# A change to a kernel

A Trainium2 kernel in raw Bass. Each change is traced through the code before it is run; then its result is given, and at the end why.

## The inputs

From the reference program:

~~~python
kernel_name = 'mk_adaln_d2_jaxref_r4_bd8e20'
~~~

The reference program's inputs, by name, type and shape:

~~~text
L0_attn_x: float32 [4, 1024, 256]
L0_attn_Wq: float32 [256, 256]
L0_attn_bq: float32 [256]
L0_attn_Wk: float32 [256, 256]
L0_attn_bk: float32 [256]
L0_attn_Wv: float32 [256, 256]
L0_attn_bv: float32 [256]
L0_attn_Wbeta: float32 [16, 256]
L0_attn_bbeta: float32 [16]
L0_attn_Wo: float32 [256, 256]
L0_attn_bo: float32 [256]
L0_attn_wq_conv: float32 [256, 4]
L0_attn_bq_conv: float32 [256]
L0_attn_wk_conv: float32 [256, 4]
L0_attn_bk_conv: float32 [256]
L0_attn_wv_conv: float32 [256, 4]
L0_attn_bv_conv: float32 [256]
L0_attn_norm_w: float32 [16]
L0_ffn_router_w: float32 [256, 16]
L0_ffn_wg_r: float32 [16, 256, 64]
L0_ffn_wu_r: float32 [16, 256, 64]
L0_ffn_wd_r: float32 [16, 64, 256]
L0_ffn_wg_s: float32 [2, 256, 128]
L0_ffn_wu_s: float32 [2, 256, 128]
L0_ffn_wd_s: float32 [2, 128, 256]
L0_c: float32 [4, 256]
L0_wmod: float32 [256, 1536]
L1_attn_W_in: float32 [256, 256]
L1_attn_b_in: float32 [256]
L1_attn_W_qkva: float32 [2048, 256]
L1_attn_b_qkva: float32 [2048]
L1_attn_W_y: float32 [256, 512]
L1_attn_b_y: float32 [256]
L1_attn_W_out: float32 [256, 256]
L1_attn_b_out: float32 [256]
L1_attn_h0_re: float32 [8, 32, 32]
L1_attn_h0_im: float32 [8, 32, 32]
L1_ffn_uzman_embeddings: float32 [8, 256]
L1_ffn_W1: float32 [8, 256, 1024]
L1_ffn_b1: float32 [8, 1024]
L1_ffn_W2: float32 [8, 1024, 256]
L1_ffn_b2: float32 [8, 256]
L1_ffn_onbellek_durumu: float32 [8]
L1_c: float32 [4, 256]
L1_wmod: float32 [256, 1536]
~~~

## The kernel

This version passes the check below. Parts that the changes do not touch are left out, as marked.

~~~python
from contextlib import ExitStack
import numpy as np
import concourse.bass as bass
from concourse import mybir
F32 = mybir.dt.float32
I32 = mybir.dt.int32
U32 = mybir.dt.uint32
ALU = mybir.AluOpType
ACT = mybir.ActivationFunctionType
AX = mybir.AxisListType
P = 128
B, L, D = 4, 1024, 256
KC = D // P
SEG = 128
NSEG = L // SEG
NT = B * SEG
H0, HD0, TAPS = 16, 16, 4
PAST = TAPS - 1
HC = P // HD0
E0, MID0, SHARED0 = 16, 64, 256
TILES0 = (E0 * MID0 + SHARED0) // P
SHARED_TILES = SHARED0 // P
# ... lines 23 to 25 left out
HG = 2
HP = 4
LEVELS = 7
INNER = 5
STEPS = LEVELS + 1
BLK = 32
# ... lines 32 to 34 left out
REGION = B * L + T1
TILES1 = (2 * B * L + E1 * (T1 - 1)) // T1
SLOT = 1024
SLOTS = 5
UP0_AT, DOWN0_AT = 0, TILES0 // 2
V_AT = DOWN0_AT + len(DOWN0)
QKA_AT = V_AT + 1
Y_AT = QKA_AT + 3
EXPERT_AT = Y_AT + 1
EXPERT_LOADS = [(w, e, half) for e in range(E1) for w in range(2) for half in range(2)]
LOADS = EXPERT_AT + len(EXPERT_LOADS)
STRIDE = 4096
CH = 32
ARENA = 22528
NCH = SEG // CH
SUB_STEPS = (1, 11, 15, 18, 20, 22, 24, 26, 27, 30)
GRAM_BANKS = [(4, 5, 0, 1), (2, 3, 6, 7)]
COLS = {}
def column_layout():
    at = 0
    for name, n in (("bqkv", 6), ("bqkv_conv", 6), ("w_conv", 24), ("norm_w", 1), ("bbeta", 1),
                    ("b_in", 2), ("b_qka", 12), ("b_y", 2), ("b1", E1 * HT1)):
        COLS[name] = (at, n)
        at += n
    return at
NCOLS = column_layout()
CONSTS = {}
def const_layout():
    at = 0
    for name, n in (("ident", P), ("ones16", P), ("ones", P), ("head_of", HP), ("rev16", 16), ("rev8", 8),
                    ("up8", 8), ("masks", LEVELS * 64), ("sel", ROUTED0 * P)):
        CONSTS[name] = (at, n)
        at += n
    return at
NCONST = const_layout()
ROWS = {"bo": (0, D), "b_out": (D, D), "b_v": (2 * D, 512), "cache": (2 * D + 512, E1)}
NROWS = 2 * D + 512 + E1
class Signal:
    def __init__(self, handle, stride):
        self.handle, self.stride, self.count = handle, stride, 0
def build(nc, ins, out):
    with ExitStack() as ctx:
        def sb(name, shape, dt=F32):
            return ctx.enter_context(nc.sbuf_tensor(name, shape, dt))
# ... lines 79 to 94 left out
        before = sb("before", [P, P])
# ... lines 96 to 107 left out
        def col(name, i=0):
            return cols[:, COLS[name][0] + i:COLS[name][0] + i + 1]
        def const(name):
            a, n = CONSTS[name]
            if a > CONSTS["masks"][0]:
                a -= LEVELS * 64
            return consts[:, a:a + n]
        def row(name):
            a, n = ROWS[name]
            return rows[:, a:a + n]
        ident = const("ident")
        sel = const("sel")[0:E0].rearrange("p (c j) -> p c j", c=ROUTED0)
        X = sb("X", [P, B, D])
# ... lines 121 to 130 left out
        VK = sb("VK", [P, 2, B, D])
        Kp = sb("Kp", [P, KC, B, P])
        NA = sb("NA", [P, 2, H0, B, CH])
# ... lines 134 to 143 left out
        def carve(offset, shape):
            n = int(np.prod(shape[1:]))
            flat = arena[0:shape[0], offset:offset + n]
            assert offset + n <= ARENA, (offset, n)
            names = "abcdef"[:len(shape) - 1]
            view = flat if len(shape) == 2 else flat.rearrange(
                f"p ({' '.join(names)}) -> p {' '.join(names)}",
                **{k: v for k, v in zip(names, shape[1:])})
            return view, offset + n
# ... lines 153 to 165 left out
        XX, _ = carve(14000, [P, 2, NCH, H0, HD0])
        WT, _ = carve(16048, [P, KC, NCH, SEG])
# ... lines 168 to 188 left out
        def level_table(hg, lev, r=slice(0, 2)):
            n = NT >> lev
            return TTs[hg][:, r] if lev == 0 else wide_T[:, r, NT - 2 * n:NT - n]
# ... lines 192 to 218 left out
        bank = [ctx.enter_context(nc.psum_tensor(f"bank{i}", [P, 512], F32)) for i in range(8)]
        signals = []
        def signal(name, stride=STRIDE):
            s = Signal(ctx.enter_context(nc.semaphore(name)), stride)
            signals.append(s)
            return s
# ... lines 225 to 232 left out
        started = signal("started")
        seg_open = signal("seg_open")
        passed = signal("passed")
        x_in = signal("x_in", 16)
        x_next_in = signal("x_next_in", 32)
        x_out = signal("x_out", 16)
# ... lines 239 to 245 left out
        ln_var_ok = signal("ln_var_ok")
        xn_ok = signal("xn_ok")
        px_free = signal("px_free")
        conv_ok = signal("conv_ok")
# ... lines 250 to 261 left out
        x_done = signal("x_done")
# ... lines 263 to 318 left out
        o_sq = signal("o_sq")
        ot_ok = signal("ot_ok")
        exp_ok = signal("exp_ok")
        sg_ok = signal("sg_ok")
# ... lines 323 to 353 left out
        def up(s, who=None):
            s.count += 1
            if who is not None:
                last[who] = s
            return s.handle, 1
        def up16(s):
            s.count += 16
            return s.handle, 16
        def top_up(eng, mine):
            for s in mine:
                assert s.count <= s.stride
                if s.count < s.stride:
                    eng.sem_inc(s.handle, s.stride - s.count)
                s.count = 0
        def turns(turn):
            turn(-1, False, True)
            for seg in range(NSEG - 1):
                turn(seg, True, True)
            turn(NSEG - 1, True, False)
        n_d = nc.dram_tensor("n_d", (NCH, CH, H0 * B, CH), F32, kind="Internal").ap()
        u_d = nc.dram_tensor("u_d", (2, H0 * B, 2, CH, CH), F32, kind="Internal").ap()
        h_d = nc.dram_tensor("h_d", (E1 * REGION + T1, D), F32, kind="Internal").ap()
        y_d = nc.dram_tensor("y_d", (TILES1 * T1, D), F32, kind="Internal").ap()
        x_d = nc.dram_tensor("x_d", (NSEG, P, B, D), F32, kind="Internal").ap()
        x_seg = ins["x"].rearrange("b (s p) d -> s p b d", p=SEG)
        out_seg = out.rearrange("b (s p) d -> s p b d", p=SEG)
        block = ctx.enter_context(nc.Block())
        TABLES = [(w_qkv, "w_qkv"), (w_beta, "w_beta"), (w_o, "w_o"), (w_router, "w_router"), (w_in, "w_in"),
                  (w_out, "w_out"), (w_emb, "w_emb"),
                  (cols, "cols"), (c_cols, "c_cols")]
        wmod = [arena[:, 12288 + i * KC * 1536:12288 + (i + 1) * KC * 1536].rearrange("p (k n) -> p k n", k=KC)
                for i in range(2)]
        masks = arena[:, 9216:9216 + LEVELS * 64]
        apart = arena[:, 4608:4608 + P].bitcast(I32)
        counting = arena[:, 5120:5120 + TILES1].bitcast(I32)
        @block.sync
        def _(sp):
            for t, name in TABLES:
                sp.dma_start(t[:], ins[name]).then_inc(tables_in.handle, 16)
            sp.dma_start(rows[:, :], ins["rows"].partition_broadcast(P)).then_inc(tables_in.handle, 16)
            m0, m1 = CONSTS["masks"][0], CONSTS["sel"][0]
            sp.dma_start(consts[:, 0:m0], ins["consts"][:, 0:m0]).then_inc(tables_in.handle, 16)
            sp.dma_start(consts[:, m0:], ins["consts"][:, m1:]).then_inc(tables_in.handle, 16)
            sp.dma_start(masks, ins["consts"][:, m0:m1]).then_inc(tables_in.handle, 16)
            for i in range(2):
                sp.dma_start(wmod[i], ins["wmod"][i]).then_inc(tables_in.handle, 16)
            for g in range(HG):
                for b in range(B):
                    sp.dma_start(H3[:, g, b, 1:3], ins["h0"][:, g]).then_inc(tables_in.handle, 16)
            def turn(seg, rest, nxt):
                def at(s, k):
                    return s.handle, (seg + 1) * s.stride + k
                sp.wait_ge(started.handle, (seg + 1) * 4 + 4)
                sp.sem_inc(seg_open.handle, 1)
                def load_next():
                    src = x_seg[bass.ds(seg + 2, 1)] if rest else x_seg[1:2]
                    sp.dma_start(X_next, src.rearrange("a p b d -> (a p) b d")).then_inc(*up16(x_next_in))
                if not rest:
                    sp.dma_start(X_next, x_seg[0:1].rearrange("a p b d -> (a p) b d")).then_inc(*up16(x_next_in))
                    sp.wait_ge(*at(xn_ok, 1))
                    load_next()
                def load(n):
                    if n >= SLOTS:
                        was = n - SLOTS
                        if was < DOWN0_AT:
                            free = at(up_mm, 2 * was + 2)
                        elif was < V_AT:
                            d = was - DOWN0_AT
                            free = at(down0_used, d + 1) if d + 1 < len(DOWN0) else at(res, 4)
                        elif was < QKA_AT:
                            free = at(v_mm, B)
                        elif was < Y_AT:
                            free = at(plane_mm, 4 * (was - QKA_AT + 1))
                        else:
                            free = at(y3_mm, KC)
                        sp.wait_ge(*free)
                    sp.dma_start(ring[:, n % SLOTS, :], ins["w_ring"][n]).then_inc(*up16(ring_in[n % SLOTS]))
                if rest:
                    here = x_seg[bass.ds(seg, 1)] if nxt else x_seg[NSEG - 1:NSEG]
                    sp.wait_ge(x_out.handle, (seg + 1) * x_out.stride)
                    sp.dma_start(X[:, :, :], here.rearrange("a p b d -> (a p) b d")).then_inc(*up16(x_in))
                    for n in range(SLOTS):
                        load(n)
                if nxt:
                    sp.wait_ge(*at(na_ok, 16))
                    sp.dma_start(n_d.rearrange("c s g t -> (c s) (g t)"),
                                 NA[:, 0].rearrange("p h b t -> p (h b t)")).then_inc(*up16(n_out))
                    sp.wait_ge(*at(n_out, 16))
                    for half in range(2):
                        src = n_d[2 * half:2 * half + 2].rearrange("c s g t -> g (c s) t")
                        sp.dma_start(Nsub[64 * half:64 * half + 64].rearrange("p c s t -> p (c s) t"), src)\
                            .then_inc(*up16(n_in))
                if rest:
                    for n in range(SLOTS, EXPERT_AT):
                        load(n)
                if nxt:
                    sp.wait_ge(*at(sub_ok, 1))
                    sp.dma_start(u_d.rearrange("a g c s t -> (a g) (c s t)"),
                                 Usub.rearrange("p c s t -> p (c s t)")).then_inc(*up16(u_out))
                    sp.wait_ge(*at(u_out, 16))
                    for c in range(NCH):
                        src = u_d[c // 2, :, c % 2].rearrange("g s t -> s g t")
                        sp.dma_start(NA[CH * c:CH * c + CH, 0].rearrange("p h b t -> p (h b) t"), src)\
                            .then_inc(*up16(u_in))
                if rest:
                    if nxt:
                        sp.wait_ge(*at(y3_mm, KC))
                        sp.wait_ge(*at(state_ok, HG))
                        load_next()
                    sp.wait_ge(*at(x_done, 6))
                    there = x_d[bass.ds(seg, 1)] if nxt else x_d[NSEG - 1:NSEG]
                    sp.dma_start(there.rearrange("a p b d -> (a p) b d"), X[:, :, :]).then_inc(*up16(x_out))
                    if nxt:
                        sp.wait_ge(*at(x_next_in, 16))
                sp.sem_inc(passed.handle, 1)
                top_up(sp, [x_in, x_next_in, x_out, n_out, n_in, u_out, u_in, *ring_in])
            turns(turn)
            TURNS = NSEG + 1
            sp.wait_ge(started.handle, 4 * TURNS + 4)
            sp.wait_ge(plan_ok.handle, 1)
            for e in range(E1):
                r = sp.value_load(pad_i[0:1, e:e + 1], min_val=0, max_val=E1 * REGION - T1)
                sp.dma_start(h_d[bass.ds(r, T1)].rearrange("(j p) d -> p j d", p=P), zeros).then_inc(*up16(zero_out))
            sp.dma_start(h_d[E1 * REGION:].rearrange("(j p) d -> p j d", p=P), zeros).then_inc(*up16(zero_out))
            def load_w1(i):
                e = sp.value_load(plan_i[0:1, 0, i:i + 1], min_val=0, max_val=E1 - 1)
                both = ins["w_ring"][bass.ds(e * 4 + EXPERT_AT, 2)]
                sp.dma_start(w1[:, i % 2], both.rearrange("n p c -> p n c")).then_inc(*up16(w1_in[i % 2]))
                sp.dma_start(b1[:, i % 2], ins["cols"][:, bass.ds(e * HT1 + COLS["b1"][0], HT1)])\
                    .then_inc(*up16(w1_in[i % 2]))
            def load_w2(i):
                e = sp.value_load(plan_i[0:1, 0, i:i + 1], min_val=0, max_val=E1 - 1)
                both = ins["w_ring"][bass.ds(e * 4 + EXPERT_AT + 2, 2)]
                sp.dma_start(w2[:, i % 2], both.rearrange("n p c -> p n c")).then_inc(*up16(w2_in[i % 2]))
                sp.dma_start(b2[:, i % 2], ins["b2"][bass.ds(e, 1)].rearrange("a d -> (a d)").partition_broadcast(P))\
                    .then_inc(*up16(w2_in[i % 2]))
            def load_rows(i):
                r = sp.value_load(plan_i[0:1, 1, i:i + 1], min_val=0, max_val=E1 * REGION)
                sp.dma_start(h_rows[:, i % 2], h_d[bass.ds(r, T1)].rearrange("(j p) d -> p j d", p=P))\
                    .then_inc(*up16(rows_in[i % 2]))
            def store_rows(i):
                sp.dma_start(y_d[i * T1:(i + 1) * T1].rearrange("(j p) d -> p j d", p=P), y_rows[:, i % 2])\
                    .then_inc(*up16(y_out[i % 2]))
            for i in range(2):
                load_w1(i)
            sp.wait_ge(h_out.handle, NSEG * h_out.stride)
            sp.wait_ge(zero_out.handle, 16 * (E1 + 1))
            for i in range(2):
                load_rows(i)
            for i in range(2):
                load_w2(i)
            for i in range(TILES1):
                if i + 2 < TILES1:
                    sp.wait_ge(turned.handle, i + 1)
                    load_rows(i + 2)
                    sp.wait_ge(hid1_ok.handle, 4 * (i + 1))
                    load_w1(i + 2)
                if i:
                    sp.wait_ge(y_ok.handle, i)
                    if i + 1 < TILES1:
                        load_w2(i + 1)
                    store_rows(i - 1)
            sp.wait_ge(y_ok.handle, TILES1)
            store_rows(TILES1 - 1)
            sp.wait_ge(x_out.handle, TURNS * x_out.stride)
            for s in range(3):
                sp.dma_start(x_of[:, s], x_d[s]).then_inc(*up16(x_back[s]))
            for s in range(NSEG):
                sp.wait_ge(mixed_ok.handle, s + 1)
                sp.dma_start(out_seg[s], mixed[:, s % 3]).then_inc(*up16(mixed_out[s % 3]))
                if s + 3 < NSEG:
                    sp.dma_start(x_of[:, s % 3], x_d[s + 3]).then_inc(*up16(x_back[s % 3]))
            for s in range(3):
                sp.wait_ge(mixed_out[s].handle, 16 * len(range(s, NSEG, 3)))
        @block.scalar
        def _(act):
            me = "act"
            NTAB = 16 * (len(TABLES) + 6 + HG * B)
            act.wait_ge(tables_in.handle, NTAB)
            act.activation(silu_c[:, :, :, :].rearrange("p a k b -> p (a k b)"),
                           c_cols[:, :, :, :].rearrange("p a k b -> p (a k b)"), ACT.Silu).then_inc(silu_done.handle, 1)
            act.wait_ge(emb_sum.handle, 1)
            act.activation(emb_rnorm[:, :], bank[1][:, 0:E1], ACT.Sqrt).then_inc(emb_root.handle, 1)
            act.wait_ge(emb_root.handle, 1)
            act.sem_inc(started.handle, 1)
            def turn(seg, rest, nxt):
                def at(s, k):
                    return s.handle, (seg + 1) * s.stride + k
                def settle():
                    s = last[me]
                    act.wait_ge(s.handle, (seg + 1) * s.stride + s.count)
                act.wait_ge(seg_open.handle, seg + 2)
                def norm_root(n):
                    act.wait_ge(*at(ln_var_ok, n + 1))
                    act.activation(ln_std[:, :], ln_var[:, :], ACT.Sqrt).then_inc(*up(ln_root, me))
                def norm_modulate(n, blk, which):
                    act.wait_ge(*at(ln_tr, n + 1))
                    for k in range(KC):
                        for b in range(B):
                            ins_ = act.activation(hT[:, k, b, :], bank[k][:, b * SEG:(b + 1) * SEG], ACT.Identity,
                                                  bias=shift_scale[:, blk, which, k, b:b + 1],
                                                  scale=shift_scale[:, blk, which + 1, k, b:b + 1])
                    ins_.then_inc(*up(hT_ok, me))
                def layer_norm(n, blk, which):
                    norm_root(n)
                    norm_modulate(n, blk, which)
                def delta_state():
                    act.wait_ge(*at(tx_mm, 1))
                    for j in range(NCH):
                        act.activation(XX[:, :, j].rearrange("p x h e -> p h x e"),
                                       bank[4 + j][:, :].rearrange("p (h x e) -> p h x e", h=H0, x=2), ACT.Copy)\
                            .then_inc(*up(xx_ok, me))
                    for k in range(KC):
                        act.wait_ge(*at(wt_mm, k + 1))
                        act.activation(WT[:, k].rearrange("p j t -> p (j t)"), bank[6 + k][:, :], ACT.Copy)\
                            .then_inc(*up(wt_ok, me))
                def delta_out():
                    act.wait_ge(*at(az_mm, 1))
                    for k in range(KC):
                        act.activation(Osq[:, k].rearrange("p b h e -> p (b h e)"), bank[4 + k][:, :], ACT.Square)\
                            .then_inc(*up(o_sq, me))
                    act.wait_ge(*at(o_var, 1))
                    act.activation(o_sum[:, 2], o_sum[:, 1], ACT.Sqrt).then_inc(*up(root, me))
                    for k in range(KC):
                        act.wait_ge(*at(ot_mm, k + 1))
                        act.activation(oT[:, k].rearrange("p b t -> p (b t)"), bank[2 + k][:, :], ACT.Copy)\
                            .then_inc(*up(ot_ok, me))
                if rest:
                    norm_root(0)
                if nxt:
                    if not rest:
                        layer_norm(0, 0, 0)
                    for z in range(3):
                        for k in range(KC):
                            n = z * KC + k
                            act.wait_ge(*at(proj, n + 1))
# ... lines 590 to 639 left out
                    def mag_sqrt(hg):
                        act.wait_ge(*at(mag_ok, hg + 1))
                        act.activation(t2[:, 0], t1[:, 0], ACT.Sqrt).then_inc(*up(mag_root, me))
# ... lines 643 to 716 left out
                top_up(act, [ln_root, hT_ok, px_ok, beta_ok, root, sq_ok, par_ok, k_tok_ok, v_tok_ok,
                             kpT_ok, xx_ok, wt_ok, o_sq, ot_ok, exp_ok, sg_ok, u_ok, plane_ok, mag_root,
                             hx_ok, laid, y2_ok, kt_ok, y3_ok, h_tok_ok, rt_root, rt_exp])
                act.sem_inc(started.handle, 1)
            turns(turn)
            for i in range(TILES1):
# ... lines 723 to 732 left out
        def _(dve):
            me = "dve"
            NTAB = 16 * (len(TABLES) + 6 + HG * B)
            steps = [0]
            def once(ins_):
                steps[0] += 1
                ins_.then_inc(mod_rows_taken.handle, 1)
                dve.wait_ge(mod_rows_taken.handle, steps[0])
# ... lines 741 to 762 left out
            once(dve.reciprocal(emb_rnorm[:, :], emb_rnorm[:, :]))
            dve.sem_inc(mod_cols.handle, 1)
            half_t = arena[:, 8192:8192 + 512]
            for i in range(8):
# ... lines 767 to 791 left out
            once(dve.tensor_copy(next_row[:, :], region[:, :]))
            dve.sem_inc(started.handle, 1)
            def turn(seg, rest, nxt):
                def at(s, k):
                    return s.handle, (seg + 1) * s.stride + k
                def settle():
                    s = last[me]
                    dve.wait_ge(s.handle, (seg + 1) * s.stride + s.count)
                def step(ins_):
                    ins_.then_inc(*up(dve_step, me))
                    settle()
                def norm_sums(n, rows_=X):
                    if rows_ is not X:
                        dve.wait_ge(*at(x_next_in, 16 if n in (0, 3) else 32))
                    if me in last:
                        settle()
                    for b in range(B):
                        ins_ = dve.bn_stats(ln_stats[:, b, :], rows_[:, b, :])
                    step(ins_)
                    dve.sem_inc(passed.handle, 1)
                    for b in range(B):
                        ins_ = dve.bn_aggr(ln_mv[:, b, :], ln_stats[:, b, :])
                    step(ins_)
                    dve.tensor_scalar(ln_var[:, :], ln_mv[:, :, 1], 1e-5, None, ALU.add).then_inc(*up(ln_var_ok, me))
                def norm_rows(n, rows_=X):
                    dve.wait_ge(*at(ln_root, n + 1))
                    step(dve.reciprocal(ln_rstd[:, :], ln_std[:, :]))
                    for b in range(B):
                        ins_ = dve.tensor_scalar(xn[:, b, :], rows_[:, b, :], ln_mv[:, b, 0:1], ln_rstd[:, b:b + 1],
                                                 ALU.subtract, ALU.mult)
                    ins_.then_inc(*up(xn_ok, me))
                def layer_norm(n, rows_=X):
                    norm_sums(n, rows_)
                    norm_rows(n, rows_)
                def residual(n, banks, blk, which, bias):
                    for j in range(2):
                        two = slice(2 * j, 2 * j + 2)
                        dve.wait_ge(*at(res, 2 * n + j + 1))
                        y = bank[banks[j]][:, :].rearrange("p (b d) -> p b d", b=2)
                        g = gates[:, blk, which, two]
                        if bias is None:
                            step(dve.tensor_tensor(xn[:, two], y, g, ALU.mult))
                        else:
                            step(dve.tensor_tensor(xn[:, two], y, row(bias).unsqueeze(1).to_broadcast([P, 2, D]),
                                                   ALU.add))
                            step(dve.tensor_tensor(xn[:, two], xn[:, two], g, ALU.mult))
                        dve.tensor_tensor(X[:, two], X[:, two], xn[:, two], ALU.add).then_inc(*up(x_done, me))
                dve.wait_ge(seg_open.handle, seg + 2)
                def flat4(v):
                    return v.rearrange("p k b h -> p (k b h)")
                def substitute(first, end):
                    for t in range(first, end):
                        part = sub_prod[:, :, 0:t * t].rearrange("p c (j s) -> p c j s", s=t)
                        step(dve.tensor_tensor(part, Usub[:, :, 0:t, 0:t],
                                               Nsub[:, :, t, 0:t].unsqueeze(2).to_broadcast([P, 2, t, t]), ALU.mult))
                        step(dve.tensor_reduce(Usub[:, :, 0:t, t], part, AX.X, ALU.add))
                def chunk(c):
                    q = slice(CH * c, CH * c + CH)
                    for k in range(KC):
                        dve.wait_ge(*at(ws_mm, KC * c + k + 1))
                        dve.tensor_tensor(Zc[q, k].rearrange("p j (h e) -> p j h e", e=HD0),
                                          XX[q, 0, :, k * HC:(k + 1) * HC],
                                          bank[2 + k][q, :].rearrange("p (j h e) -> p j h e", j=NCH, e=HD0), ALU.subtract)\
                           .then_inc(*up(z_ok, me))
                    for k in range(KC):
                        dve.wait_ge(*at(su_mm, KC * c + k + 1))
                        step(dve.tensor_tensor(S_add[:, k], bank[6 + k][:, :].rearrange("p (b j) -> p b j", b=B),
                                               const("ones16").unsqueeze(1).to_broadcast([P, B, P]), ALU.mult))
                        dve.tensor_tensor(S0[:, k], S0[:, k], S_add[:, k], ALU.add).then_inc(*up(s_ok, me))
                def delta_out():
                    dve.wait_ge(*at(o_sq, KC))
                    rq = flat4(norms[:, 1])
                    total, var, root_, f = [flat4(o_sum[:, i]) for i in range(4)]
                    step(dve.tensor_reduce(total, Osq.rearrange("p k b h e -> p (k b h) e"), AX.X, ALU.add))
                    step(dve.tensor_tensor(f, rq, rq, ALU.mult))
                    step(dve.tensor_tensor(total, total, f, ALU.mult))
                    dve.tensor_scalar(var, total, 1.0 / HD0, 1e-6, ALU.mult, ALU.add).then_inc(*up(o_var, me))
                    dve.wait_ge(*at(root, 2))
                    step(dve.reciprocal(f, root_))
                    step(dve.tensor_tensor(f, f, rq, ALU.mult))
                    for k in range(KC):
                        dve.tensor_tensor(On[:, k].rearrange("p b h e -> p (b h) e"),
                                          bank[4 + k][:, :].rearrange("p (g e) -> p g e", e=HD0),
                                          o_sum[:, 3, k].rearrange("p b h -> p (b h)").unsqueeze(2)
                                          .to_broadcast([P, B * HC, HD0]), ALU.mult).then_inc(*up(on_ok, me))
                if nxt:
                    if not rest:
                        layer_norm(0, X_next)
                if rest:
                    dve.wait_ge(*at(x_in, 16))
                    residual(0, (0, 1), 0, 0, "bo")
                    layer_norm(0)
                if nxt:
                    for z in range(3):
# ... lines 886 to 902 left out
                        for k in range(KC):
                            n = z * KC + k
                            dve.tensor_copy(past[:, n], PX[:, k, :, SEG:]).then_inc(*up(px_free, me))
                        dve.sem_inc(*up(conv_ok))
                    dve.wait_ge(*at(root, 1))
                    every = norms[:, :, :, :, :].rearrange("p z k b h -> p (z k b h)")
# ... lines 909 to 930 left out
                if rest:
                    def wide(v, n):
                        return v.unsqueeze(2).to_broadcast([P, B, n])
                    def pick(best, hot, scores, tie, rev, s1, s2, m):
                        n = rev.shape[-1]
                        step(dve.tensor_reduce(best, scores, AX.X, ALU.max))
                        step(dve.tensor_tensor(s1, scores, wide(best, n), ALU.is_equal))
                        if tie is not None:
                            step(dve.tensor_scalar(s1, s1, 1e30, -1e30, ALU.mult, ALU.add))
                            step(dve.tensor_tensor(s1, s1, tie, ALU.add))
                            step(dve.tensor_reduce(m, s1, AX.X, ALU.max))
                            step(dve.tensor_tensor(s1, s1, wide(m, n), ALU.is_equal))
                        step(dve.tensor_tensor(s2, s1, rev.unsqueeze(1).to_broadcast([P, B, n]), ALU.mult))
                        step(dve.tensor_reduce(m, s2, AX.X, ALU.max))
                        step(dve.tensor_tensor(hot, s2, wide(m, n), ALU.is_equal))
                    def hidden_tile(i):
                        h = hid0[:, i].rearrange("p b t -> p (b t)")
                        dve.wait_ge(*at(sg_ok, i + 1))
                        dve.wait_ge(*at(up_mm, i + 1))
                        ins_ = dve.tensor_tensor(h, sg0[:, i % 2].rearrange("p b t -> p (b t)"),
                                                 bank[3 * (i % 2) + 1][:, :], ALU.mult)
                        if i >= SHARED_TILES:
                            step(ins_)
                            ins_ = dve.tensor_tensor(h, h, bank[3 * (i % 2) + 2][:, :], ALU.mult)
                        ins_.then_inc(*up(hid0_ok, me))
# ... lines 956 to 979 left out
                    if nxt:
                        dve.wait_ge(*at(n_in, n_in.stride))
                    for i in range(SHARED_TILES, TILES0):
                        hidden_tile(i)
# ... lines 984 to 989 left out
                    if nxt:
                        substitute(SUB_STEPS[-1], CH)
                        dve.sem_inc(*up(sub_ok))
                    def values():
                        for b in range(B):
                            dve.wait_ge(*at(v_mm, b + 1))
                            step(dve.tensor_tensor(V3[:, b, :, 1:3, :].rearrange("p h r e -> p h (r e)"),
                                                   bank[4 + b][:, :].rearrange("p (h j) -> p h j", h=H1),
                                                   row("b_v").rearrange("p (h j) -> p h j", h=H1), ALU.add))
                            dve.tensor_scalar(V3[:, b, :, 0, :], V3[:, b, :, 2, :], -1.0, None, ALU.mult)\
                               .then_inc(*up(v3_ok, me))
                    flat = "p r b t -> p r (b t)"
                    def twice(v):
                        return v.unsqueeze(1).to_broadcast([P, 2, v.shape[-1]])
# ... lines 1004 to 1033 left out
                    for hg in range(HG):
# ... lines 1035 to 1059 left out
                        else:
                            dve.wait_ge(*at(zeroed, 1))
                        dve.sem_inc(passed.handle, 1)
                        take_scores(hg, 0)
                        settle()
                        for lev in range(LEVELS):
# ... lines 1066 to 1073 left out
                            def over(v):
                                return v.unsqueeze(1).unsqueeze(3).to_broadcast([P, 2, B * nb, m])
                            def tmp(t):
                                return t[:, :, 0:NT // 2].rearrange("p r (n m) -> p r n m", m=m)
# ... lines 1078 to 1087 left out
                            if lev == 0:
                                dve.wait_ge(*at(plane_ok, 6 * hg + 6))
                                dve.sem_inc(passed.handle, 1)
                            dve.tensor_tensor(tmp(u1), kk, over(Ta[:, 0]), ALU.mult).then_inc(*up(dve_step, me))
                            dve.tensor_tensor(tmp(u2), kk, over(Ta[:, 1]), ALU.mult).then_inc(*up(dve_step, me))
# ... lines 1093 to 1095 left out
                            dve.wait_ge(*at(scored, STEPS * hg + lev + 2))
                            dve.sem_inc(passed.handle, 1)
                            step(dve.tensor_tensor(q_hi, tmp(t1), tmp(t2), ALU.add))
                            dve.tensor_scalar(q_lo[:, 0], q_hi[:, 1], -1.0, None, ALU.mult).then_inc(*up(q_ready, me))
# ... lines 1100 to 1126 left out
                    def flat2(v):
                        return v.rearrange("p b e -> p (b e)")
# ... lines 1129 to 1134 left out
                    step(dve.tensor_tensor(rt[:, 11], rt[:, 7], rt[:, 9], ALU.add))
                    dve.sem_inc(*up(hot_ok))
                    dve.tensor_tensor(rs[:, 10], rs[:, 7], rs[:, 6], ALU.subtract).then_inc(*up(rt_gap, me))
                    dve.wait_ge(*at(rank_mm, 1))
# ... lines 1139 to 1145 left out
                    dve.tensor_copy(pos_now[:, :], pos.rearrange("p k b -> p (k b)")).then_inc(*up(pos_ok, me))
                    this = slice(NSEG - 1, NSEG) if not nxt else bass.ds(seg, 1)
                    step(dve.tensor_copy(where[:, this].rearrange("p s k b -> p (s k b)"), pos.rearrange("p k b -> p (k b)")))
                    dve.wait_ge(*at(rt_exp, 1))
# ... lines 1150 to 1158 left out
                if nxt and not rest:
                    dve.wait_ge(*at(n_in, n_in.stride))
                    substitute(1, CH)
                    dve.sem_inc(*up(sub_ok))
                    layer_norm(1, X_next)
                    for c in range(NCH):
                        chunk(c)
                    delta_out()
                settle()
                top_up(dve, [dve_step, ln_var_ok, xn_ok, px_free, conv_ok, kp_ok, na_ok, sub_ok, z_ok, s_ok, o_var, on_ok,
                             logit_sub, comb_ok, comb_copied, hid0_ok, x_done, mag_ok, v3_ok, a_ok,
                             q_ready, masked, state_ok, hsq_ok, rt_var, rt_gap, hot_ok,
                             pos_ok, k_ready])
                dve.sem_inc(started.handle, 1)
            turns(turn)
            planned = [0]
            def plan_step(ins_):
                planned[0] += 1
                ins_.then_inc(dve_step.handle, 1)
                dve.wait_ge(dve_step.handle, (NSEG + 1) * dve_step.stride + planned[0])
            dve.wait_ge(started.handle, 4 * (NSEG + 1) + 4)
            plan_step(dve.memset(zeros, 0.0))
# ... lines 1181 to 1222 left out
            def columns(i):
                dve.wait_ge(turned.handle, i + 1)
                if i >= 2:
                    dve.wait_ge(h1_mm.handle, 4 * (i - 1))
                dve.tensor_copy(h_cols[:, i % 2].rearrange("p k t -> p (k t)"), bank[6 + i % 2][:, :]).then_inc(*up(cols_ok))
# ... lines 1228 to 1240 left out
                    dve.wait_ge(mixed_out[s % 3].handle, 16 * (s // 3))
                m = mixed[:, s % 3]
                for b in range(B):
                    ins_ = dve.tensor_scalar(m[:, b], y_of[:, s % 3, 0, b], share[:, s, 0, b:b + 1], None, ALU.mult)
                plan_step(ins_)
                for b in range(B):
                    ins_ = dve.scalar_tensor_tensor(m[:, b], y_of[:, s % 3, 1, b], share[:, s, 1, b:b + 1], m[:, b],
                                                    ALU.mult, ALU.add)
                plan_step(ins_)
                plan_step(dve.tensor_tensor(m, m, gates[:, 1, 1], ALU.mult))
                dve.wait_ge(x_back[s % 3].handle, 16 * (s // 3 + 1))
                dve.tensor_tensor(m, m, x_of[:, s % 3], ALU.add).then_inc(*up(mixed_ok))
        @block.gpsimd
        def _(pool):
            me = "pool"
            pool.iota(apart, [[1, P]], base=0, channel_multiplier=-1).then_inc(numbered.handle, 1)
            pool.iota(counting, [[1, TILES1]], base=0, channel_multiplier=0).then_inc(numbered.handle, 1)
            for c in range(NCH):
                pool.wait_ge(numbered.handle, 2 + c)
                pool.iota(near[CH * c:CH * c + CH, :], [[1, CH]], base=0, channel_multiplier=-1).then_inc(numbered.handle, 1)
            pool.sem_inc(started.handle, 1)
            def turn(seg, rest, nxt):
                def at(s, k):
                    return s.handle, (seg + 1) * s.stride + k
                def settle():
                    s = last[me]
                    pool.wait_ge(s.handle, (seg + 1) * s.stride + s.count)
                if rest:
                    pool.wait_ge(*(at(sub_ok, 1) if nxt else at(ln_var_ok, 2)))
                    pool.sem_inc(passed.handle, 1)
                    pool.memset(near_score.rearrange("p h b r t -> p (h b r t)"), 0.0).then_inc(*up(zeroed, me))
                    pool.memset(Hx[:, :, :, :, :].rearrange("p b r h j -> p (b r h j)"), 0.0).then_inc(*up(zeroed, me))
                    pool.memset(score[:, :, :, :, :].rearrange("p h b r t -> p (h b r t)"), 0.0).then_inc(*up(zeroed, me))
                    settle()
                    pool.wait_ge(*at(h_tok_ok, 2))
                    pool.wait_ge(*at(pos_ok, 1))
                    pool.sem_inc(passed.handle, 1)
                    for k in range(2):
                        for b in range(B):
                            spot = bass.IndirectOffsetOnAxis(ap=pos_now[:, k * B + b:k * B + b + 1], axis=0)
                            pool.indirect_dma_start(out=h_d, out_offset=spot, in_=h_tok[:, b, :], in_offset=None)\
                                .then_inc(h_out.handle, 16)
                    pool.wait_ge(h_out.handle, (seg + 1) * h_out.stride)
                else:
                    pool.wait_ge(seg_open.handle, seg + 2)
                pool.sem_inc(passed.handle, 1)
                top_up(pool, [zeroed])
                pool.sem_inc(started.handle, 1)
            turns(turn)
            pool.wait_ge(spots_ok.handle, 1)
            for s in range(2):
                pool.wait_ge(y_out[s].handle, 16 * len(range(s, TILES1, 2)))
            for s in range(NSEG):
                if s >= 3:
                    pool.wait_ge(mixed_ok.handle, s - 2)
                for k in range(2):
                    for b in range(B):
                        spot = bass.IndirectOffsetOnAxis(ap=y_at[:, s, k, b:b + 1], axis=0)
                        pool.indirect_dma_start(out=y_of[:, s % 3, k, b], out_offset=None, in_=y_d, in_offset=spot)\
                            .then_inc(*up16(y_back[s % 3]))
        @block.tensor
        def _(pe):
            NTAB = 16 * (len(TABLES) + 6 + HG * B)
            mm = pe.matmul
            pe.wait_ge(tables_in.handle, NTAB)
            pe.wait_ge(emb_sq.handle, 2)
            esq = arena[:, 4096:4096 + KC * E1].rearrange("p (k e) -> p k e", k=KC)
            for k in range(KC):
                i_ = mm(bank[1][:, 0:E1], const("ones"), esq[:, k], start=(k == 0), stop=(k == KC - 1))
            i_.then_inc(emb_sum.handle, 1)
            for blk in range(2):
                for w, src in enumerate((0, 1, 3, 4)):
                    for kc in range(KC):
                        at_ = ((blk * 4 + w) * KC + kc) * B
                        for k in range(KC):
                            i_ = mm(bank[0][:, at_:at_ + B], wmod[blk][:, k, src * D + kc * P:src * D + kc * P + P],
                                    silu_c[:, blk, k, :], start=(k == 0), stop=(k == KC - 1))
            i_.then_inc(mod_cols.handle, 1)
            pe.wait_ge(mod_cols.handle, 2)
            c_wide = arena[:, 0:2 * KC * B * P].rearrange("p (a k b j) -> p a k b j", a=2, k=KC, b=B)
            for i in range(8):
                blk, g = i // 4, (i // 2) % 2
                for j in range(2):
                    b = 2 * (i % 2) + j
                    for k in range(KC):
                        src = (2 + 3 * g) * D
                        i_ = mm(bank[i][:, j * D:(j + 1) * D], c_wide[:, blk, k, b], wmod[blk][:, k, src:src + D],
                                start=(k == 0), stop=(k == KC - 1))
                i_.then_inc(mod_rows.handle, 1)
            pe.sem_inc(started.handle, 1)
            def turn(seg, rest, nxt):
                def at(s, k):
                    return s.handle, (seg + 1) * s.stride + k
                def rhs(t, k):
                    return t[:, k].rearrange("p b t -> p (b t)")
                def turn_rows(n):
                    pe.wait_ge(*at(xn_ok, n + 1))
                    for k in range(KC):
                        for b in range(B):
                            i_ = pe.transpose(bank[k][:, b * SEG:(b + 1) * SEG], xn[:, b, k * P:(k + 1) * P], ident)
                    i_.then_inc(*up(ln_tr))
                def layer_norm(n):
                    turn_rows(n)
                    pe.wait_ge(*at(hT_ok, n + 1))
                def channels(dst, w, cols_, src, n=KC):
                    for k in range(n):
                        i_ = mm(dst, w[:, k, cols_], rhs(src, k), start=(k == 0), stop=(k == n - 1))
                    return i_
                def tokens(banks, src, w):
                    for j in range(2):
                        for i in range(2):
                            for k in range(KC):
                                i_ = mm(bank[banks[j]][:, i * D:(i + 1) * D], src[:, k, 2 * j + i, :], w[:, k, :],
                                        start=(k == 0), stop=(k == KC - 1))
                        i_.then_inc(*up(res))
                def delta_inputs():
# ... lines 1357 to 1403 left out
                    for k in range(KC):
                        pe.wait_ge(*at(kpT_ok, 1 if k == 0 else KC))
                        if k:
                            pe.wait_ge(*at(v_tok_ok, 2))
                        pe.sem_inc(passed.handle, 1)
                        for b in range(B):
                            for c in range(NCH):
# ... lines 1411 to 1420 left out
                def delta_solve():
                    pe.wait_ge(*at(u_in, u_in.stride))
                    pe.wait_ge(*at(v_tok_ok, 2))
                    if rest:
                        pe.wait_ge(*at(state_ok, HG))
                        pe.wait_ge(*at(y2_ok, 2 * HG))
                    pe.sem_inc(passed.handle, 1)
                    for h in range(H0):
                        for b in range(B):
# ... lines 1430 to 1435 left out
                        pe.wait_ge(*at(xx_ok, NCH))
                        for j in range(NCH):
                            i_ = pe.transpose(bank[6 + k][:, j * SEG:(j + 1) * SEG],
                                              XX[:, 1, j, k * HC:(k + 1) * HC].rearrange("p h e -> p (h e)"), ident)
                        i_.then_inc(*up(wt_mm))
                def delta_chunks():
                    if rest:
                        pe.wait_ge(*at(h_tok_ok, 2))
                    for c in range(NCH):
                        q = slice(CH * c, CH * c + CH)
                        for k in range(KC):
                            pe.wait_ge(*at(wt_ok, KC))
                            if c:
                                pe.wait_ge(*at(s_ok, KC * (c - 1) + k + 1))
                            for j in range(NCH):
                                i_ = mm(bank[2 + k][q, j * P:(j + 1) * P], WT[:, k, j, q], S0[:, k, (j - c) % B, :],
                                        start=True, stop=True)
                            i_.then_inc(*up(ws_mm))
                        for k in range(KC):
                            for b in range(B):
                                mm(bank[4 + k][q, b * P:(b + 1) * P], Qc[:, k, b, q], S0[:, k, b, :],
                                   start=(b == 0), stop=False, skip_group_check=True)
                        for k in range(KC):
                            pe.wait_ge(*at(z_ok, KC * c + k + 1))
                            for b in range(B):
                                i_ = mm(bank[6 + k][:, b * P:(b + 1) * P], Kp[q, k, b, :], Zc[q, k, (b + c) % NCH, :],
                                        start=True, stop=True)
                            i_.then_inc(*up(su_mm))
                    for k in range(KC):
                        for b in range(B):
                            for h in range(HC):
                                e = slice(HD0 * h, HD0 * (h + 1))
                                for c in range(NCH):
                                    q = slice(CH * c, CH * c + CH)
                                    i_ = mm(bank[4 + k][q, b * P + HD0 * h:b * P + HD0 * (h + 1)], NA[q, 1, k * HC + h, b, :],
                                            Zc[q, k, (b + c) % NCH, e], start=False, stop=True, skip_group_check=True)
                    i_.then_inc(*up(az_mm))
                def delta_out():
                    for k in range(KC):
                        pe.wait_ge(*at(on_ok, k + 1))
                        for b in range(B):
                            i_ = pe.transpose(bank[2 + k][:, b * SEG:(b + 1) * SEG],
                                              On[:, k, b].rearrange("p h e -> p (h e)"), ident)
                        i_.then_inc(*up(ot_mm))
                pe.wait_ge(seg_open.handle, seg + 2)
                if rest:
                    tokens((0, 1), oT, w_o)
                if nxt:
                    if not rest:
                        layer_norm(0)
                    delta_inputs()
                if rest:
                    if nxt:
                        pe.wait_ge(*at(na_ok, 16))
                    else:
                        pe.wait_ge(*at(x_done, 2))
                    layer_norm(0)
                    for b in range(B):
                        for k in range(KC):
                            i_ = mm(bank[7][:, b * E0:(b + 1) * E0], hT[:, k, b, :], w_router[:, k, :],
                                    start=(k == 0), stop=(k == KC - 1))
                    i_.then_inc(*up(router))
                    def slot(n):
                        pe.wait_ge(*at(ring_in[n % SLOTS], 16 * (n // SLOTS + 1)))
                        return ring[:, n % SLOTS, :]
                    def spread(i):
                        mm(bank[3 * (i % 2) + 2][:, :], sel[:, i - SHARED_TILES, :], combT[:, :, :].rearrange("e b t -> e (b t)"),
                           start=True, stop=True).then_inc(*up(up_mm))
                    def turn_weights(n, src, width):
                        for b in range(B):
                            i_ = pe.transpose(bank[6][0:width, b * SEG:(b + 1) * SEG], src[:, b, :], ident)
                        i_.then_inc(*up(comb_tr))
                    for i in range(TILES0):
                        if i % 2 == 0:
                            both = slot(UP0_AT + i // 2).rearrange("p (g k c) -> p g k c", g=2, k=KC)
                        if i == SHARED_TILES + 2:
                            pe.wait_ge(*at(comb_ok, 1))
                            turn_weights(0, lg[:, 9], E0)
                            pe.wait_ge(*at(comb_copied, 1))
                            spread(i - 2)
                            spread(i - 1)
                        if i >= 2:
                            pe.wait_ge(*at(sg_ok, i - 1))
                            pe.wait_ge(*at(hid0_ok, i - 1))
                        c = slice((i % 2) * P, (i % 2 + 1) * P)
                        channels(bank[3 * (i % 2)][:, :], both[:, 0], c, hT).then_inc(*up(gate_mm))
                        i_ = channels(bank[3 * (i % 2) + 1][:, :], both[:, 1], c, hT)
                        if i < SHARED_TILES:
                            i_.then_inc(*up(up_mm))
                        elif i >= SHARED_TILES + 2:
                            spread(i)
# ... lines 1527 to 1553 left out
                    for hg in range(HG):
                        Q3, K2 = Q3s[hg], K2s[hg]
                        for k in range(STEPS):
# ... lines 1557 to 1569 left out
                            pe.wait_ge(*at(q_ready, hg * (STEPS + 1) + k + 1))
                            pe.sem_inc(passed.handle, 1)
                            for b in range(B):
                                for r in range(2):
# ... lines 1574 to 1673 left out
                else:
                    pe.wait_ge(*at(rank_mm, 1))
                pe.sem_inc(passed.handle, 1)
                top_up(pe, [ln_tr, proj, beta_mm, k_tok_mm, v_tok_mm, kpT_mm, gram_mm, tx_mm, wt_mm, ws_mm, su_mm, az_mm, ot_mm, nrm, res, router, comb_tr, gate_mm, up_mm, down0_used, u_mm, plane_mm, v_mm,
                            scored, y_mm, kt_mm, r_mm, y3_mm, h_tok_mm, rank_mm])
                pe.sem_inc(started.handle, 1)
            turns(turn)
            def turn_tile(i):
                pe.wait_ge(rows_in[i % 2].handle, 16 * (i // 2 + 1))
                if i >= 2:
                    pe.wait_ge(cols_ok.handle, i - 1)
                for k in range(KC):
                    for j in range(2):
                        i_ = pe.transpose(bank[6 + i % 2][:, k * T1 + j * P:k * T1 + (j + 1) * P],
                                          h_rows[:, i % 2, j, k * P:(k + 1) * P], ident)
                i_.then_inc(*up(turned))
            def hidden(i):
                pe.wait_ge(w1_in[i % 2].handle, 32 * (i // 2 + 1))
                pe.wait_ge(cols_ok.handle, i + 1)
                for t in range(HT1):
                    if i and t % 2 == 0:
                        pe.wait_ge(hid1_ok.handle, 4 * (i - 1) + t // 2 + 1)
                    for k in range(KC):
                        at_ = k * SLOT // KC + t % 4 * P
                        i_ = mm(bank[t // 2][:, (t % 2) * T1:(t % 2 + 1) * T1], w1[:, i % 2, t // 4, at_:at_ + P], h_cols[:, i % 2, k],
                                start=(k == 0), stop=(k == KC - 1))
                    if t % 2:
                        i_.then_inc(*up(h1_mm))
# ... lines 1702 to 1718 left out
INPUTS = {"x": (B, L + SEG, D), "w_qkv": (P, KC, 3 * D), "w_beta": (P, KC, H0), "w_o": (P, KC, D),
# ... lines 1720 to 1722 left out
def constants():
    t = np.zeros((P, NCONST), np.float32)
    def put(name, v):
        a, n = CONSTS[name]
        t[:v.shape[0], a:a + n] = v
# ... lines 1728 to 1732 left out
    put("rev16", np.tile(16.0 - np.arange(16), (P, 1)))
    put("rev8", np.tile(8.0 - np.arange(8), (P, 1)))
    put("up8", np.tile(1.0 + np.arange(8), (P, 1)))
# ... lines 1736 to 1745 left out
def kernel(**inputs):
# ... lines 1747 to 1749 left out
    def chunks(w):
        return w.reshape(-1, P, w.shape[-1]).transpose(1, 0, 2)
    def column(v):
        return v.reshape(-1, P).T
    def planes(w):
        v = w.reshape(HG, P, 4, 2, *w.shape[1:])
        return np.stack([v[g, :, c, r] for g in range(HG) for c in (3, 0, 1) for r in range(2)])
# ... lines 1757 to 1764 left out
    cols_ += [np.tile(a["L0_attn_norm_w"], P // HD0)[:, None], bbeta, column(a["L1_attn_b_in"]),
              planes(b_qkva).T, column(a["L1_attn_b_y"]), column(a["L1_ffn_b1"].reshape(-1))]
    h0 = np.stack([a["L1_attn_h0_re"], a["L1_attn_h0_im"]], 2).reshape(HG, P, 2, HD1).transpose(1, 0, 2, 3)
    def hidden_columns(shared, routed):
        both = [w.transpose(1, 0, 2).reshape(D, -1) for w in (shared, routed)]
        return np.concatenate(both, 1)
# ... lines 1771 to 1801 left out
    ins = {k: nc.dram_tensor(f"in_{k}", v.shape, mybir.dt.from_np(v.dtype), kind="ExternalInput").ap()
           for k, v in arrays.items()}
    out = nc.dram_tensor("out_x", (B, L, D), F32, kind="ExternalOutput").ap()
# ... lines 1805 to 1809 left out
~~~

## The check

Each version is built for the chip and then run in the instruction-level simulator with its race detector on. The run must end, and the outputs must be finite and agree with the reference within bounds. A version can fail by a data race, a semaphore race, a deadlock, NaN or inf, wrong values, a read of memory that it has not written, or a refusal by the build. The simulator fills memory that was never written with NaN and refuses most reads of bytes that still belong to an earlier tile. The race detector takes semaphore waits and drains, with what follows from them, as order. Queue order serves between TensorE's matmuls and transposes, except in the row-tile case below; on another engine it does not order a compute instruction's write after an earlier compute instruction's read, whatever the distance. It also counts as data races, when nothing orders them, two engines on one PSUM bank and 32-partition quadrant, reads included; two matmuls from different row tiles of one tiling mode into one bank and quadrant; and two Pool instructions in which different Q7 cores both read or both write the same 16 partitions, the cores being counted from each operand's start partition. A wait on an engine's compute instruction covers its earlier compute instructions. Most reads of SBUF or PSUM bytes last written under another tensor's name are refused, padding included.

## Change 1, to the kernel above

~~~diff
--- before.py
+++ after.py
@@ -403,8 +403,9 @@
             def turn(seg, rest, nxt):
                 def at(s, k):
                     return s.handle, (seg + 1) * s.stride + k
-                sp.wait_ge(started.handle, (seg + 1) * 4 + 4)
-                sp.sem_inc(seg_open.handle, 1)
+                if seg < 0:
+                    sp.wait_ge(started.handle, 4)
+                    sp.sem_inc(seg_open.handle, 1)
                 def load_next():
                     src = x_seg[bass.ds(seg + 2, 1)] if rest else x_seg[1:2]
                     sp.dma_start(X_next, src.rearrange("a p b d -> (a p) b d")).then_inc(*up16(x_next_in))
@@ -542,7 +543,8 @@
                 def settle():
                     s = last[me]
                     act.wait_ge(s.handle, (seg + 1) * s.stride + s.count)
-                act.wait_ge(seg_open.handle, seg + 2)
+                if seg < 0:
+                    act.wait_ge(seg_open.handle, 1)
                 def norm_root(n):
                     act.wait_ge(*at(ln_var_ok, n + 1))
                     act.activation(ln_std[:, :], ln_var[:, :], ACT.Sqrt).then_inc(*up(ln_root, me))
@@ -836,7 +838,8 @@
                                                    ALU.add))
                             step(dve.tensor_tensor(xn[:, two], xn[:, two], g, ALU.mult))
                         dve.tensor_tensor(X[:, two], X[:, two], xn[:, two], ALU.add).then_inc(*up(x_done, me))
-                dve.wait_ge(seg_open.handle, seg + 2)
+                if seg < 0:
+                    dve.wait_ge(seg_open.handle, 1)
                 def flat4(v):
                     return v.rearrange("p k b h -> p (k b h)")
                 def substitute(first, end):
@@ -1282,7 +1285,7 @@
                                 .then_inc(h_out.handle, 16)
                     pool.wait_ge(h_out.handle, (seg + 1) * h_out.stride)
                 else:
-                    pool.wait_ge(seg_open.handle, seg + 2)
+                    pool.wait_ge(seg_open.handle, 1)
                 pool.sem_inc(passed.handle, 1)
                 top_up(pool, [zeroed])
                 pool.sem_inc(started.handle, 1)
@@ -1477,8 +1480,10 @@
                             i_ = pe.transpose(bank[2 + k][:, b * SEG:(b + 1) * SEG],
                                               On[:, k, b].rearrange("p h e -> p (h e)"), ident)
                         i_.then_inc(*up(ot_mm))
-                pe.wait_ge(seg_open.handle, seg + 2)
+                if seg < 0:
+                    pe.wait_ge(seg_open.handle, 1)
                 if rest:
+                    pe.wait_ge(ot_ok.handle, seg * ot_ok.stride + KC)
                     tokens((0, 1), oT, w_o)
                 if nxt:
                     if not rest:
~~~

### Trace

1. The hunks in order.
- SP turn: the waits on `started` and the increments of `seg_open` remain only for seg = -1.
- ACT turn: the wait `seg_open >= seg + 2` becomes `seg_open >= 1`, only for seg = -1.
- DVE turn: the same edit.
- Pool turn: the branch without `rest` (seg = -1 only) waits for 1 instead of seg + 2 = 1.
- PE turn: the same edit as ACT, and with `rest` a new `wait_ge(ot_ok, seg * stride + KC)` before `tokens((0, 1), oT, w_o)`, which reads oT and writes banks 0 and 1.

2. Values of the first gate. Four engines do `sem_inc(started, 1)` before turn -1, so `started` reaches 4. SP's wait `(seg + 1) * 4 + 4` at seg = -1 was 4, and is 4 now. `seg_open` goes to 1, which ACT, DVE, PE and Pool wait for. Turn -1 is unchanged for all five.

3. Can the later gates deadlock? No wait for `seg_open` above 1 remains in the printed lines, so its value of 1 is enough. SP's final `started >= 4 * TURNS + 4` = 4*9 + 4 = 40; ACT, DVE, Pool and PE each add 1 before the turns and 1 in each of 9 turns, 40 in all. That wait can be met.

4. The new PE wait. In turn 0 it asks for ot_ok >= 0*4096 + 2. ACT's `delta_out` increments `ot_ok` twice, once per k, in turn -1, where the base is (seg + 1)*4096 = 0. In turn 3 it asks for 3*4096 + 2, the base of turn 2 plus 2. In turn 7 it asks for 7*4096 + 2, turn 6's. Each comes from the preceding turn, and ACT does not need PE's next turn to give it. The wait orders PE's read of oT after ACT's copies, so that dependency is replaced.

5. Do the stride bases survive without the barrier? `top_up` brings each signal in its list to a full stride on the engine that owns it, and a wait made with `at` in turn seg + 1 asks for at least the next base plus k. A fast engine therefore cannot meet such a next-turn wait with a slower engine's current count. For the SP signals, `x_next_in` gets 32 in turn -1, and in a middle turn 16 plus a top-up of 16 after SP has waited for the DMA. `x_out` gets a top-up of 16 in turn -1, then one DMA of 16 in each turn, with stride 16. These bases hold.

6. What the barrier also did was close reuse of buffers from one turn to the next. The first SP access to shared SBUF in a later turn is:
`sp.wait_ge(x_out.handle, (seg + 1) * x_out.stride)` then
`sp.dma_start(X[:, :, :], here...)`.
Turn 0 waits for 16, supplied by the top-up of turn -1. In turn -1 DVE uses X_next (`layer_norm(0, X_next)`, `layer_norm(1, X_next)`), so this load does not meet an old X read. Turn 0 is clean for X.

7. In turn 1 the wait is for x_out >= 32. The second 16 is the completion of turn 0's store of X to x_d. SP issues that store after `at(x_done, 6)`. So the question is which DVE instructions may still read X after the sixth `x_done`.

8. `x_done` is incremented twice by each `residual`, once per pair of batches, at its last add. Six is therefore three residuals: layer 0 attention, layer 0 feed-forward, layer 1 attention. `residual(0, ...)` is printed; the other two are in omitted lines, but the store's count of 6 fixes their number.

9. The updated X must still be normalised for the layer 1 experts. The printed `norm_sums` has the case `n in (0, 3)` for X_next with threshold 16: norm 0 is turn -1's, so norm 3 is the next segment's norm in a middle turn. Norms 0, 1 and 2 of that turn are on X. Norm 0 follows `residual(0)`; norm 1 feeds layer 1 attention, norm 2 the layer 1 feed-forward network. Norm 2 needs the value after the third residual. Its `bn_stats(ln_stats[:, b, :], rows_[:, b, :])` starts after `settle()`, hence after the sixth `x_done`, and `norm_rows` reads `rows_[:, b, :]` again only after a round trip to ACT: `ln_var_ok`, Sqrt, `ln_root`. The call itself is in lines left out; its need follows from the counts and the data flow, as h_tok and the routing scores are built after it.

10. Is there an edge from those reads to SP's load of X in turn 1? After x_done 6 SP does: store X, wait `at(x_next_in, 16)`, `sem_inc(passed)`, `top_up`, then turn 1's wait on `x_out` and the load. `x_next_in` counts an SP DMA issued after `y3_mm` and `state_ok`, of which `y3_mm` feeds the third residual. `x_out` counts an SP DMA. Neither depends on norm 2. `top_up` only increments. The removed wait, `started >= (seg + 1) * 4 + 4`, was the edge: DVE increments `started` after its final `settle()`. Nothing printed replaces it.

11. Could timing or queue order close it? SP and DVE are different processors, and the Trainium skill (Architecture, The Big Picture) says engines synchronise only through semaphores. A wait on the sixth `x_done` covers DVE's earlier instructions and not `bn_stats` or `tensor_scalar`, issued later. The DMA write of X[:, 0:4, :] covers exactly the bytes they read. The pair is unordered on every schedule, whether or not the load happens to land late enough to leave the values right.

12. Remaining places. PE's new start writes banks 0 and 1 with only `ot_ok` and its own prior waits (`rank_mm` was incremented by PE) before it. DVE and ACT consumers late in the previous turn, such as the routing scores, may read banks after that; those bank assignments are in omitted lines, so this stays open. The Pool scatter in turn 0 reads h_tok and pos_now, and ACT or DVE may rewrite them in turn 1; Pool's wait for `h_out` orders only Pool, but the rewriting comes late in the turn. Its memsets of near_score, Hx and score wait for `at(sub_ok, 1)` of the turn, which DVE gives after much of its own work.

13. Weighing: no printed wait can starve, the new `ot_ok` threshold is right, and the build gets no new operand form. The fault met first is turn 1's DMA into X against turn 0's third normalisation on DVE. Bank reuse at PE's early start would be another fault of the same class. The forecast is a report of a data race on X.

Verdict before the run: it fails with a data race (chance of passing: 7 in 100).

### Result

The version failed with a data race.

~~~text
RaceCondition: Single-core race (core 0)
WRITE(X) without proper synchronization with prior op READ(X) which is DVE instruction #719, but this WRITE is only synchronized with DVE instructions through #718. The current op is SDMA packets on HWDGE queue of SP (qSPDynamicHW) engines 0,1,2,3,4,5,6,7,8,9,10,11,12,13,14,15 (#57 on engine 0).
Prior Instruction I-7492 : DVE BNStats wait:S[x_done]>=4102 out=[dt.float32@ln_stats_set:[[24, 128], [1, 6]]] in=[dt.float32@X_set:[[1024, 128], [1, 256]]] 
Current Instruction I-144 :  SP DMACopy wait:S[x_out]>=32 out=[dt.float32@X_set:[[1024, 128], [256, 4], [1, 256]]] in=[dt.float32@in_x_set+32768:[[256, 128], [294912, 4], [1, 256]]] queue=qSPDynamicHW mode=Copy oob_is_err=True cce_op=AluOpType.bypass single_packet=False ant_dge_precooked=True  update:S[x_in]+=16
~~~

## Trying a fix

Step 10 found it: I-7492, `BNStats` behind x_done>=4102 (4096+6, turn 0's third residual), reads X, and I-144 waits only for x_out>=32. SP needs DVE's previous turn finished; `at(xn_ok, 0)` needs DVE's top-up after `settle()`, without restoring the barrier.

~~~diff
--- before.py
+++ after.py
@@ -433,4 +433,5 @@
                     here = x_seg[bass.ds(seg, 1)] if nxt else x_seg[NSEG - 1:NSEG]
                     sp.wait_ge(x_out.handle, (seg + 1) * x_out.stride)
+                    sp.wait_ge(*at(xn_ok, 0))
                     sp.dma_start(X[:, :, :], here.rearrange("a p b d -> (a p) b d")).then_inc(*up16(x_in))
                     for n in range(SLOTS):
~~~

The threshold (seg + 1) * 4096 is reached only by DVE's top-up, behind `settle()`, so every earlier DVE read of X precedes the load. DVE finishes that turn without this load, so no cycle arises, and this turn's `xn_ok` increments follow `x_in`. The remaining risk is PE's early start: banks 0 and 1 and the inputs of `delta_inputs` rest on `ot_ok`, which likely covers DVE's and ACT's tails, though that order is in omitted lines. Chance of passing: 66 in 100.

The patched version passed the check.

The run confirms that the load of X is now ordered; the patched version was not run on a chip. It cures the fault but adds more order than needed. "SP needs DVE's previous turn finished" is too strong: only the third normalisation's reads, and any later read of X in left-out lines, must precede the load. Given up is the overlap of this load, and of the ring loads that SP issues after it, with the rest of DVE's turn. The reach of `ot_ok` was a guess at left-out lines; no run tested that hunk alone.

## Why change 1 failed

A reload of a shared buffer must be ordered after its last reader, and a semaphore wait on an engine covers only instructions up to the one that gave the count. Before the change SP's per-turn wait on `started` protected these lines, since DVE increments it after `settle()`.

A chip could give wrong values: the load may overwrite X under the normalisation. Chip timing was not run.

The trace in hindsight. The forecast was right. Steps 9 and 10 decided it. The call to the third normalisation is in left-out lines, and the reported BNStats confirms it. Step 9 calls norm 3 the next segment's norm; in a middle turn `load_next` fetches `x_seg[bass.ds(seg + 2, 1)]`, so it is the norm of segment seg + 2. The forecast does not rest on this.

Step 12 closes the Pool scatter with "the rewriting comes late in the turn", which is timing and not order. For `pos_now` a chain can be read: Pool waits for `h_out` before the memset that gives the next turn's first `zeroed`, and DVE has `dve.wait_ge(*at(zeroed, 1))` before the copy to `pos_now`, in a branch whose condition is left out. For `h_tok` the order rests on left-out lines. Step 12 also names only `sub_ok` for Pool's memsets; in the last turn they wait for `at(ln_var_ok, 2)`.

Step 10's claim that `y3_mm` feeds the third residual is a guess from left-out lines, and the finding does not need it. PE's early start on banks 0 and 1 stands unchanged in the patched version, so the checker found no fault there.

To carry over. When a barrier between loop turns is removed, list for each buffer that a DMA or another engine rewrites in the next turn the last readers and writers on every engine, and check that a wait, or a chain of waits, orders the rewrite after all of them, the last reader as well as the last writer.
